# A change to a kernel

A Trainium2 kernel in Tile for eight cores. Each change is traced through the code before it is run; then its result is given, and at the end why.

## The inputs

From the reference program:

~~~python
kernel_name = 'mk_conv_attn_hybrid_d2_conv_nhwc256_r2_eed214'
~~~

The reference program's inputs, by name, type and shape, before any split over the cores:

~~~text
x: bfloat16 [4, 48, 48, 128]
L0_conv_sin: bfloat16 [48, 48, 16]
L0_conv_cos: bfloat16 [48, 48, 16]
L0_conv_mask: bfloat16 [8, 2304, 2304]
L0_conv_Wq: bfloat16 [128, 128]
L0_conv_bq: bfloat16 [128]
L0_conv_Wk: bfloat16 [128, 128]
L0_conv_bk: bfloat16 [128]
L0_conv_Wv: bfloat16 [128, 128]
L0_conv_bv: bfloat16 [128]
L0_conv_dw_w: bfloat16 [5, 5, 1, 128]
L0_conv_dw_b: bfloat16 [128]
L0_conv_Wo: bfloat16 [128, 128]
L0_conv_bo: bfloat16 [128]
L1_attn_Wq: bfloat16 [128, 128]
L1_attn_bq: bfloat16 [128]
L1_attn_Wk: bfloat16 [128, 128]
L1_attn_bk: bfloat16 [128]
L1_attn_Wv: bfloat16 [128, 128]
L1_attn_bv: bfloat16 [128]
L1_ffn_Wr: bfloat16 [128, 8]
L1_ffn_br: bfloat16 [8]
L1_ffn_W1: bfloat16 [8, 128, 256]
L1_ffn_b1: bfloat16 [8, 256]
L1_ffn_W2: bfloat16 [8, 256, 128]
L1_ffn_b2: bfloat16 [8, 128]
L1_ffn_gamma: bfloat16 [128]
L1_ffn_beta: bfloat16 [128]
~~~

## The kernel

This version passes the check below. Parts that the changes do not touch are left out, as marked.

~~~python
import concourse.bass as bass
import concourse.tile as tile
from concourse import mybir
from concourse.masks import make_identity
DT = mybir.dt
BF = DT.bfloat16
F32 = DT.float32
AF = mybir.ActivationFunctionType
ALU = mybir.AluOpType
AX = mybir.AxisListType
GROUPS = [list(range(8))]
NT = 2304
# ... lines 13 to 19 stand in the diff
        "L0_conv_mask": (ax, None, None),
        "L0_conv_Wq": (None, ax),
# ... lines 22 to 35 stand in the diff
    const = tc.sbuf_pool(name="const", bufs=1)
# ... lines 37 to 111 stand in the diff
                tp = ps.tile([128, 6, 128], BF, name="tp", tag="tp")
                for i in range(6):
                    nc.tensor.transpose(tp[:, i, :], xt[b][:, g * 6 + i, :], ident[:])
                nc.scalar.copy(xT[b][:, :, g * 6:(g + 1) * 6], tp[:].rearrange("c i p -> c p i"))
                for s in range(2):
                    nc.vector.bn_stats(st[:, g * 2 + s, :], tp[:, s * 3:(s + 1) * 3, :].rearrange("c i p -> c (i p)"))
            nc.vector.bn_aggr(mv[:, b, :], st[:].rearrange("p a b -> p (a b)"))
        gm = pp.tile([128, 128], F32, name="gm")
        nc.gpsimd.memset(gm[:], 0.25)
        gmv = gm[:].rearrange("p (g f) -> p g f", f=4)
        nc.gpsimd.affine_select(out=gmv, in_=gmv, compare_op=ALU.is_ge, fill=0.0, base=0,
                                pattern=[[-4, 32], [0, 4]], channel_multiplier=1)
# ... lines 124 to 129 left out
        gps = ps.tile([128, 8], F32, name="gps", tag="small")
        nc.tensor.matmul(gps[:], lhsT=gm[:], rhs=me[:].rearrange("p a b -> p (a b)"), start=True, stop=True)
        ga = pp.tile([128, 2, 4], F32, name="ga")
        nc.vector.tensor_copy(ga[:].rearrange("p a b -> p (a b)"), gps[:])
        vr = pp.tile([128, 4], F32, name="vr")
        nc.vector.tensor_mul(vr[:], ga[:, 0, :], ga[:, 0, :])
        nc.vector.tensor_sub(vr[:], ga[:, 1, :], vr[:])
        rs = pp.tile([128, 4], F32, name="rs")
        nc.scalar.activation(rs[:], vr[:], AF.Ln, bias=eps5[:])
        nc.scalar.activation(rs[:], rs[:], AF.Exp, scale=-0.5)
        nmr = pp.tile([128, 4], F32, name="nmr")
        nc.vector.tensor_mul(nmr[:], ga[:, 0, :], rs[:])
        nc.vector.tensor_scalar_mul(nmr[:], nmr[:], -1.0)
# ... lines 143 to 347 stand in the diff
    tn = ct([128, 18, 128], BF, "tn")
    tnT = ct([128, NT], BF, "tnT")
    VB = ct([128, 18, 130], BF, "VB")
    QP = ct([128, 1152], BF, "QP")
    T2o = ct([128, 9, 128], F32, "T2o")
    def small_ln(pool, src, ntile, out_fn, eps, name):
        mvv = pool.tile([128, ntile, 2], F32, name=name + "mv")
        for i in range(ntile):
            stt = pool.tile([128, 6], F32, name=name + "st", tag=name + "st", bufs=4)
            nc.vector.bn_stats(stt[:], src[:, i, :])
            nc.vector.bn_aggr(mvv[:, i, :], stt[:])
        r = pool.tile([128, ntile], F32, name=name + "r")
        nc.scalar.activation(r[:], mvv[:, :, 1], AF.Ln, bias=eps[:])
        nc.scalar.activation(r[:], r[:], AF.Exp, scale=-0.5)
        nm = pool.tile([128, ntile], F32, name=name + "nm")
        nc.vector.tensor_mul(nm[:], mvv[:, :, 0], r[:])
        nc.vector.tensor_scalar_mul(nm[:], nm[:], -1.0)
        for i in range(ntile):
            out_fn(i, nm[:, i:i + 1], r[:, i:i + 1])
    with tc.sbuf_pool(name="p2", bufs=1) as pp, tc.psum_pool(name="p2ps", bufs=2) as ps:
        wqk = pp.tile([128, 3, 128], BF, name="wqk")
        nc.gpsimd.dma_start(out=wqk[:, 0, :], in_=ins["L1_attn_Wq"][:, :])
        nc.gpsimd.dma_start(out=wqk[:, 1, :], in_=ins["L1_attn_Wk"][:, :])
        nc.gpsimd.dma_start(out=wqk[:, 2, :], in_=ins["L1_attn_Wv"][:, :])
        brw = pp.tile([1, 2, 128], BF, name="brw")
        nc.gpsimd.dma_start(out=brw[:, 0, :], in_=ins["L1_attn_bq"][:].unsqueeze(0))
        nc.gpsimd.dma_start(out=brw[:, 1, :], in_=ins["L1_attn_bv"][:].unsqueeze(0))
        wT = pp.tile([128, 2, 128], BF, name="wT")
        tp = ps.tile([128, 2, 128], BF, name="tpw", tag="tp")
        for k in range(2):
            nc.tensor.transpose(tp[:, k, :], wqk[:, k, :], ident[:])
        nc.vector.tensor_copy(wT[:], tp[:])
        gp = ps.tile([128, 128], F32, name="gp", tag="mm")
        nc.tensor.matmul(gp[:], lhsT=wT[:, 0, :], rhs=wT[:, 1, :], start=True, stop=True)
        G = pp.tile([128, 128], BF, name="G")
        nc.vector.tensor_copy(G[:], gp[:])
        bq = pp.tile([128, 1], BF, name="bq")
        bp = ps.tile([128, 1], F32, name="bp", tag="mm")
        nc.tensor.matmul(bp[:], lhsT=brw[:, 0, :], rhs=ones[0:1, 0:1], start=True, stop=True)
        nc.vector.tensor_copy(bq[:], bp[:])
        bp2 = ps.tile([128, 1], F32, name="bp2", tag="mm")
# ... lines 389 to 391 left out
        bvp = ps.tile([128, 128], F32, name="bvp", tag="mm")
        nc.tensor.matmul(bvp[:], lhsT=ones[0:1, :], rhs=brw[:, 1, :], start=True, stop=True)
        bvb = pp.tile([128, 128], F32, name="bvb")
        nc.vector.tensor_copy(bvb[:], bvp[:])
        RL = pp.tile([8, NT], F32, name="RL")
        RB = pp.tile([8, NT], BF, name="RB")
        AT = pp.tile([128, NT], BF, name="AT")
        for g in range(6):
            sl = slice(g * 384, (g + 1) * 384)
            nc.scalar.activation(RL[:, sl], LT[:, sl], AF.Ln)
            nc.scalar.activation(RB[:, sl], RL[:, sl], AF.Exp, scale=-1.0)
            bc = ps.tile([128, 384], F32, name="bc", tag="mm")
            nc.tensor.matmul(bc[:], lhsT=E8[:].rearrange("p a b -> p (a b)"), rhs=RB[:, sl], start=True, stop=True)
            nc.vector.tensor_tensor(AT[:, sl], OT[:, sl], bc[:], ALU.mult)
            tt = ps.tile([128, 3, 128], F32, name="tt", tag="tt")
            for i in range(3):
                k = g * 3 + i
                nc.tensor.matmul(tt[:, i, :], lhsT=AT[:, k * 128:(k + 1) * 128], rhs=wo[:], start=True, stop=True)
            nc.vector.tensor_add(T[:, g * 3:(g + 1) * 3, :], tt[:], XR[:, g * 3:(g + 1) * 3, :])
        def ln1(i, nm, r):
            if i % 2 == 0:
                nc.scalar.activation(tn[:, i, :], T[:, i, :], AF.Identity, bias=nm, scale=r)
            else:
                nc.vector.tensor_scalar(tn[:, i, :], T[:, i, :], r, nm, ALU.mult, ALU.add)
        small_ln(pp, T, 18, ln1, eps5, "l1")
        for g in range(3):
            tp = ps.tile([128, 6, 128], BF, name="tp2", tag="tp")
# ... lines 419 to 427 stand in the diff
            vp = ps.tile([128, 3, 128], F32, name="vp", tag="tt")
            for i in range(3):
# ... lines 430 to 436 stand in the diff
            m = pp.tile([128, 3, 3], F32, name="m")
            for j in range(3):
                q = QP[:, (g * 3 + j) * 128:(g * 3 + j + 1) * 128]
                for c in range(2):
                    a = s1p.tile([128, 1024], F32, name="a")
                    for e in range(2):
                        c0 = c * 1024 + e * 512
                        nc.tensor.matmul(a[:, e * 512:(e + 1) * 512], lhsT=q, rhs=tnT[:, c0:c0 + 512], start=True, stop=True)
                    nc.vector.reduce_max(m[:, j, c:c + 1], a[:], axis=AX.X)
            a = s1p.tile([128, 4, 256], F32, name="a")
            for j in range(3):
                q = QP[:, (g * 3 + j) * 128:(g * 3 + j + 1) * 128]
                nc.tensor.matmul(a[:, j, :], lhsT=q, rhs=tnT[:, 2048:2304], start=True, stop=True)
            nc.vector.reduce_max(m[:, :, 2], a[:, 0:3, :], axis=AX.X)
            m2 = pp.tile([128, 3], F32, name="m2")
            nc.vector.reduce_max(m2[:], m[:], axis=AX.X)
            D = pp.tile([128, 3, 128], BF, name="D")
            for j in range(3):
                nc.vector.tensor_scalar(D[:, j, :], ident[:], m2[:, j:j + 1], -1.0, ALU.mult, ALU.mult)
            P = pp.tile([128, 18, 384], BF, name="P")
            pv = pvp.tile([128, 3, 130], F32, name="pv")
            for i in range(18):
                st = stp.tile([128, 384], F32, name="st")
                nc.tensor.matmul(st[:], lhsT=tnT[:, i * 128:(i + 1) * 128], rhs=QP[:, g * 384:(g + 1) * 384], start=True, stop=False)
                nc.tensor.matmul(st[:], lhsT=ones[:], rhs=D[:].rearrange("p a b -> p (a b)"), start=False, stop=True)
                nc.scalar.activation(P[:, i, :], st[:], AF.Exp)
                for j in range(3):
                    nc.tensor.matmul(pv[:, j, 0:129], lhsT=P[:, i, j * 128:(j + 1) * 128], rhs=VB[:, i, 0:129],
                                     start=(i == 0 and j == 0), stop=i == 17, skip_group_check=True)
            rl = pp.tile([128, 3, 1], F32, name="rl")
            nc.vector.reciprocal(rl[:], pv[:, :, 128:129])
            for j in range(3):
                nc.vector.scalar_tensor_tensor(T2o[:, g * 3 + j, :], pv[:, j, 0:128], rl[:, j, :], T2o[:, g * 3 + j, :], ALU.mult, ALU.add)
    u = ct([128, 9, 128], F32, "u")
    ub = ct([128, 9, 128], BF, "ub")
    uT = ct([128, 1152], BF, "uT")
    with tc.sbuf_pool(name="p4", bufs=1) as pp, tc.psum_pool(name="p4ps", bufs=2) as ps:
        W1 = pp.tile([128, 8, 256], BF, name="W1")
        nc.gpsimd.dma_start(out=W1[:], in_=ins["L1_ffn_W1"][:, :, :].rearrange("e d f -> d e f"))
        W2 = pp.tile([128, 8, 2, 128], BF, name="W2")
        nc.gpsimd.dma_start(out=W2[:], in_=ins["L1_ffn_W2"][:, :, :].rearrange("e (k p) d -> p e k d", p=128))
        b1r = pp.tile([16, 128], BF, name="b1r")
        nc.gpsimd.dma_start(out=b1r[:], in_=ins["L1_ffn_b1"][:, :].rearrange("e (k p) -> (e k) p", p=128))
        b2r = pp.tile([1, 8, 128], BF, name="b2r")
        nc.gpsimd.dma_start(out=b2r[:], in_=ins["L1_ffn_b2"][:, :].unsqueeze(0))
        gbr = pp.tile([1, 2, 128], BF, name="gbr")
        nc.gpsimd.dma_start(out=gbr[:, 0, :], in_=ins["L1_ffn_gamma"][:].unsqueeze(0))
        nc.gpsimd.dma_start(out=gbr[:, 1, :], in_=ins["L1_ffn_beta"][:].unsqueeze(0))
        wrb = pp.tile([128, 8], BF, name="wrb")
        nc.gpsimd.dma_start(out=wrb[:], in_=ins["L1_ffn_Wr"][:, :])
# ... lines 487 to 489 left out
        nc.gpsimd.dma_start(out=brb[:], in_=ins["L1_ffn_br"][:].unsqueeze(0))
        br = pp.tile([1, 8], F32, name="br")
        nc.gpsimd.tensor_copy(br[:], brb[:])
        b1p = ps.tile([128, 16], BF, name="b1p", tag="tp")
        nc.tensor.transpose(b1p[:], b1r[:], ident[0:16, 0:16])
        b1 = pp.tile([128, 8, 2], F32, name="b1")
        nc.vector.tensor_copy(b1[:].rearrange("p a b -> p (a b)"), b1p[:])
        gbp = ps.tile([128, 2, 128], F32, name="gbp", tag="mm")
        for k in range(2):
            nc.tensor.matmul(gbp[:, k, :], lhsT=ones[0:1, :], rhs=gbr[:, k, :], start=True, stop=True)
        gb = pp.tile([128, 2, 128], F32, name="gb")
        nc.vector.tensor_copy(gb[:], gbp[:])
        def ln2(i, nm, r):
            if i % 2 == 0:
                nc.scalar.activation(u[:, i, :], T2o[:, i, :], AF.Identity, bias=nm, scale=r)
            else:
                nc.vector.tensor_scalar(u[:, i, :], T2o[:, i, :], r, nm, ALU.mult, ALU.add)
        small_ln(pp, T2o, 9, ln2, eps5, "l2")
        nc.vector.tensor_copy(ub[:], u[:])
        sp = ps.tile([128, 1], F32, name="sp", tag="mm")
# ... lines 510 to 514 left out
        with tc.collective(replica_groups=GROUPS, shared_outs=[sall[:]], sems=1) as cc:
            (recv,) = cc.sems
            n = cc.remote_dma_broadcast_einops(sall[:], ssum[:], remote_sem=recv, repeat="R p c -> S p R c")
            cc.wait_inc(recv, n, acquire=[sall[:]])
        for g in range(3):
            tp = ps.tile([128, 3, 128], BF, name="tp3", tag="tp")
# ... lines 521 to 531 left out
        nc.tensor.matmul(lp[:], lhsT=onesf[0:1, 0:5], rhs=br[:], start=False, stop=True)
        def softmax(src, np_, w, name, scale=None):
            mxx = pp.tile([np_, 1], F32, name=name + "m")
            nc.vector.reduce_max(mxx[:], src, axis=AX.X)
# ... lines 536 to 538 left out
            nc.scalar.activation(e[:], src, AF.Exp, bias=mxx[:], accum_out=s[:])
# ... lines 540 to 543 left out
        sel = pp.tile([5, 2], F32, name="sel")
        nc.vector.tensor_copy(sel[:, 0:1], identf[0:5, 4:5])
        nc.vector.tensor_scalar(sel[:, 1:2], identf[0:5, 4:5], -float(NT), float(NT), ALU.mult, ALU.add)
        rp = ps.tile([1, 2, 8], F32, name="rp", tag="mm")
        for k in range(2):
            nc.tensor.matmul(rp[:, k, :], lhsT=sel[:, k:k + 1], rhs=rw[:], start=True, stop=True)
# ... lines 550 to 553 left out
        nc.vector.tensor_scalar(sc[:], sc[:], 1440.0, 1.0, ALU.mult, ALU.min)
# ... lines 555 to 560 left out
        wp = ps.tile([128, 2], F32, name="wp", tag="mm")
        nc.tensor.matmul(wp[:], lhsT=onesf[0:1, :], rhs=tw[:], start=True, stop=True)
# ... lines 563 to 569 left out
        for k in range(2):
            e = nc.vector.value_load(mi8[0:1, k:k + 1], min_val=0, max_val=7)
            nc.vector.tensor_copy(W1s[:, k:k + 1, :], W1[:, bass.ds(e, 1), :])
            nc.vector.tensor_copy(b1s[:, k:k + 1, :], b1[:, bass.ds(e, 1), :])
            nc.vector.tensor_scalar_mul(W2s[:, k:k + 1], W2[:, bass.ds(e, 1)], twb[:, k:k + 1])
            nc.vector.tensor_scalar_mul(b2t[:, k:k + 1, :], b2r[:, bass.ds(e, 1), :], twb[0:1, k:k + 1])
        nc.vector.tensor_add(b2s[:], b2t[:, 0, :], b2t[:, 1, :])
        HT = pp.tile([128, 4, 1152], BF, name="HT")
        for g in range(3):
            for f in range(4):
                hp = ps.tile([128, 384], F32, name="hp", tag="hp")
                nc.tensor.matmul(hp[:], lhsT=W1s[:, f // 2, (f % 2) * 128:(f % 2 + 1) * 128], rhs=uT[:, g * 384:(g + 1) * 384], start=True, stop=True)
                nc.scalar.activation(HT[:, f, g * 384:(g + 1) * 384], hp[:], AF.Gelu, bias=b1s[:, f // 2, f % 2:f % 2 + 1])
        R = pp.tile([128, 9, 128], F32, name="R")
        for g in range(3):
            yp = ps.tile([128, 3, 128], F32, name="yp", tag="mm")
            for i in range(3):
# ... lines 587 to 589 left out
                nc.tensor.matmul(yp[:, i, :], lhsT=ones[0:1, :], rhs=b2s[:], start=False, stop=True)
            nc.vector.tensor_add(R[:, g * 3:(g + 1) * 3, :], yp[:], u[:, g * 3:(g + 1) * 3, :])
        Z = pp.tile([128, 9, 128], F32, name="Z")
        def ln3(i, nm, r):
            nc.vector.tensor_scalar(Z[:, i, :], R[:, i, :], r, nm, ALU.mult, ALU.add)
        small_ln(pp, R, 9, ln3, eps5, "l3")
        mine = pp.tile([128, 9, 128], BF, name="mine")
        nc.vector.tensor_mul(Z[:], Z[:], gb[:, 0:1, :].to_broadcast([128, 9, 128]))
        nc.vector.tensor_add(mine[:], Z[:], T2o[:])
        every = pp.tile([128, 8, 1152], BF, name="every")
        with tc.collective(replica_groups=GROUPS, shared_outs=[every[:]], sems=1) as cc:
            (recv,) = cc.sems
            n = cc.remote_dma_broadcast_einops(every[:], mine[:].rearrange("p a b -> p (a b)"), remote_sem=recv, repeat="R p f -> S p R f")
            cc.wait_inc(recv, n, acquire=[every[:]])
        for r in range(8):
# ... lines 605 to 609 stand in the diff
~~~

## The check

Each version is built for the chip and then run in the instruction-level simulator with its race detector on. The run must end, and the outputs must be finite and agree with the reference within bounds. A version can fail by a data race, a semaphore race, a deadlock, NaN or inf, wrong values, a read of memory that it has not written, or a refusal by the build. The simulator fills memory that was never written with NaN and refuses most reads of bytes that still belong to an earlier tile. Tile gives a tile its slot at its first write; tiles of one tag take their slots in the order in which the code first writes them, while other ready work may be reordered; a deadlock over slots is found when the kernel is built. The race detector takes semaphore waits and drains, with what follows from them, as order. Queue order serves between TensorE's matmuls and transposes, except in the row-tile case below; on another engine it does not order a compute instruction's write after an earlier compute instruction's read, whatever the distance. It also counts as data races, when nothing orders them, two engines on one PSUM bank and 32-partition quadrant, reads included; two matmuls from different row tiles of one tiling mode into one bank and quadrant; and two Pool instructions in which different Q7 cores both read or both write the same 16 partitions, the cores being counted from each operand's start partition. A wait on an engine's compute instruction covers its earlier compute instructions. Most reads of SBUF or PSUM bytes last written under another tensor's name are refused, padding included.

## Change 1, to the kernel above

~~~diff
--- before.py
+++ after.py
@@ -13,7 +13,10 @@
 RT = 63
 NTL = 37
 NPAD = RT * NTL
-NKM = 6
+NKM = 4
+NKP = 3
+NQ = 5
+PIECES = [(0, 2016), (2016, 2304)]
 def input_shard_spec():
     ax = ("core_a", "core_b", "hbm")
     return {
@@ -22,14 +25,16 @@
         "L0_conv_Wk": (None, ax),
         "L0_conv_bq": (ax,),
         "L0_conv_bk": (ax,),
+        "L0_conv_Wv": (None, ax),
+        "L0_conv_bv": (ax,),
+        "L0_conv_dw_w": (None, None, None, ax),
+        "L0_conv_dw_b": (ax,),
     }
 def kernel(tc, ins, outs):
     nc = tc.nc
     pid = nc.partition_id()
     half = pid % 2
     bo = pid // 2
-    oth = nc.s_assert_within(pid + 1 - 2 * half, 0, 7)
-    nhalf = nc.s_assert_within(1 - half, 0, 1)
     x = ins["x"]
     xf = x[:, :, :, :].rearrange("b h w c -> (b h w) c")
     outf = outs[0][:, :, :, :].rearrange("b h w c -> (b h w) c")
@@ -37,75 +42,104 @@
     cp = const.__enter__()
     dram = tc.tile_pool(name="dram", bufs=1, space=bass.MemoryType.DRAM)
     dp = dram.__enter__()
-    def ct(shape, dtype, name):
+    def cct(shape, dtype, name):
         return cp.tile(shape, dtype, name=name)
-    ident = ct([128, 128], BF, "ident")
+    ident = cct([128, 128], BF, "ident")
     make_identity(nc, ident[:])
-    identf = ct([128, 128], F32, "identf")
+    identf = cct([128, 128], F32, "identf")
     nc.gpsimd.tensor_copy(identf[:], ident[:])
-    ones = ct([128, 128], BF, "ones")
+    ones = cct([128, 128], BF, "ones")
     nc.gpsimd.memset(ones[:], 1.0)
-    onesf = ct([128, 128], F32, "onesf")
+    onesf = cct([128, 128], F32, "onesf")
     nc.gpsimd.memset(onesf[:], 1.0)
-    eps5 = ct([128, 1], F32, "eps5")
+    eps5 = cct([128, 1], F32, "eps5")
     nc.gpsimd.memset(eps5[:], 1e-5)
-    KM = [ct([128, NT], BF, f"km{j}") for j in range(NKM)]
-    VA = ct([128, 18, 4, 32], BF, "va")
-    QX = ct([128, NPAD], BF, "qx")
-    dmask = ct([128, 4, RT], BF, "dmask")
-    Osb = ct([128, NPAD], BF, "osb")
-    XR = ct([128, 18, 128], F32, "xr")
-    sendO = dp.tile([8, 16, NT], BF, name="sendO")
-    sendL = dp.tile([8, NT], BF, name="sendL")
+    KM = [cct([128, NT], BF, f"km{j}") for j in range(NKM)]
+    KP = [cct([128, 2, NT], BF, f"kp{j}") for j in range(NKP)]
+    Q1 = [cct([128, 2, 2, 32], BF, f"q1{j}") for j in range(NQ)]
+    Q2 = [cct([128, 2, 4, 32], BF, f"q2{j}") for j in range(NQ)]
+    VA = cct([128, 18, 4, 32], BF, "va")
+    C = cct([128, NPAD + 1], BF, "c")
+    QX1 = cct([128, 2, NPAD + 1], BF, "qx1")
+    bm = cct([128, 4], F32, "bm")
+    Osb = cct([128, NPAD], BF, "osb")
+    LPo = cct([128, NT], BF, "LPo")
+    OT = cct([128, NT], BF, "OT")
+    LT = cct([8, NT], BF, "LT")
+    sendP = dp.tile([8, 16, NT], BF, name="sendP")
+    sendO = [dp.tile([8, 16, n1 - n0], BF, name=f"sendO{j}") for j, (n0, n1) in enumerate(PIECES)]
+    sendL = [dp.tile([8, n1 - n0], BF, name=f"sendL{j}") for j, (n0, n1) in enumerate(PIECES)]
     mask = ins["L0_conv_mask"]
-    def load_mask(t):
+    def load_km(t):
         n0 = t * RT
         r = min(RT, NT - n0)
         nc.sync.dma_start(out=KM[t % NKM][65:65 + r, :], in_=mask[0, n0:n0 + r, :])
-    with tc.sbuf_pool(name="pro", bufs=1) as pp, tc.sbuf_pool(name="pro2", bufs=2) as pp2, \
-            tc.psum_pool(name="props", bufs=2) as ps:
-        xt = [pp.tile([128, 18, 128], BF, name=f"xt{b}") for b in range(4)]
+    def load_kp(t):
+        n0 = t * RT
+        for s in range(2):
+            m0 = n0 + 32 * s
+            r = min(32, NT - m0)
+            for p in range(2):
+                nc.sync.dma_start(out=KP[t % NKP][64 * s + 32:64 * s + 32 + r, p, :], in_=mask[0, m0:m0 + r, :])
+    pro = tc.sbuf_pool(name="pro", bufs=1)
+    pp = pro.__enter__()
+    with tc.sbuf_pool(name="pro2", bufs=2) as pp2, tc.psum_pool(name="props", bufs=2) as ps:
+        xt = [pp2.tile([128, 18, 128], BF, name=f"xt{b}", bufs=1) for b in range(4)]
         qs = [nc.sync, nc.scalar, nc.sync, nc.scalar]
         for b in range(4):
             qs[b].dma_start(out=xt[b][:], in_=xf[b * NT:(b + 1) * NT, :].rearrange("(p i) c -> p i c", i=18))
+        sc2 = pp2.tile([128, 2, 18, 16], BF, name="sc2", bufs=1)
+        for k, nm in enumerate(("L0_conv_cos", "L0_conv_sin")):
+            nc.gpsimd.dma_start(out=sc2[:, k], in_=ins[nm][:, :, :].rearrange("h w d -> (h w) d").rearrange("(p i) d -> p i d", i=18))
         wsm = pp.tile([128, 2, 16], BF, name="wsm")
-        nc.gpsimd.dma_start(out=wsm[:, 0, :], in_=ins["L0_conv_Wq"][:, :])
-        nc.gpsimd.dma_start(out=wsm[:, 1, :], in_=ins["L0_conv_Wk"][:, :])
+        nc.scalar.dma_start(out=wsm[:, 0, :], in_=ins["L0_conv_Wq"][:, :])
+        nc.scalar.dma_start(out=wsm[:, 1, :], in_=ins["L0_conv_Wk"][:, :])
+        brow = pp.tile([1, 4, 16], BF, name="brow")
+        for k, nm in enumerate(("L0_conv_bq", "L0_conv_bk", "L0_conv_bv", "L0_conv_dw_b")):
+            nc.scalar.dma_start(out=brow[:, k, :], in_=ins[nm][:].unsqueeze(0))
         wvh = pp.tile([128, 16], BF, name="wvh")
-        nc.gpsimd.dma_start(out=wvh[:], in_=ins["L0_conv_Wv"][:, bass.ds(pid * 16, 16)])
-        sc2 = pp.tile([128, 18, 2, 16], BF, name="sc2")
-        nc.gpsimd.dma_start(out=sc2[:, :, 0, :], in_=ins["L0_conv_cos"][:, :, :].rearrange("h w d -> (h w) d").rearrange("(p i) d -> p i d", i=18))
-        nc.gpsimd.dma_start(out=sc2[:, :, 1, :], in_=ins["L0_conv_sin"][:, :, :].rearrange("h w d -> (h w) d").rearrange("(p i) d -> p i d", i=18))
-        brow = pp.tile([1, 2, 16], BF, name="brow")
-        nc.gpsimd.dma_start(out=brow[:, 0, :], in_=ins["L0_conv_bq"][:].unsqueeze(0))
-        nc.gpsimd.dma_start(out=brow[:, 1, :], in_=ins["L0_conv_bk"][:].unsqueeze(0))
-        WA = pp.tile([128, 4, 16], BF, name="WA")
-        BR = pp.tile([1, 2, 4, 16], BF, name="BR")
+        nc.scalar.dma_start(out=wvh[:], in_=ins["L0_conv_Wv"][:, :])
+        dww = pp.tile([25, 16], BF, name="dww")
+        nc.scalar.dma_start(out=dww[:], in_=ins["L0_conv_dw_w"][:, :, :, :].rearrange("a b o c -> (a b o) c"))
+        WB = pp.tile([128, 2, 4, 2, 4, 16], BF, name="WB")
+        nc.gpsimd.memset(WB[:], 0.0)
+        WVP = pp.tile([128, 4, 2, 4, 16], BF, name="WVP")
+        nc.gpsimd.memset(WVP[:], 0.0)
+        wr4 = pp.tile([128, 2, 2, 16], BF, name="wr4")
+        BR = pp.tile([1, 4, 8, 16], BF, name="BR")
+        br4 = pp.tile([1, 2, 2, 16], BF, name="br4")
         def rot4(dst, src, eng):
-            eng.tensor_copy(dst[:, 0, :], src[:, 0, :])
-            eng.tensor_scalar_mul(dst[:, 2, :], src[:, 1, :], 0.25)
-            for a, s, f in ((1, 0, 1.0), (3, 1, 0.25)):
-                d2 = dst[:, a, :].rearrange("p (i two) -> p i two", two=2)
+            for s, f in ((0, 1.0), (1, 0.25)):
+                eng.tensor_scalar_mul(dst[:, 0, s, :], src[:, s, :], f)
+                d2 = dst[:, 1, s, :].rearrange("p (i two) -> p i two", two=2)
                 s2 = src[:, s, :].rearrange("p (i two) -> p i two", two=2)
                 eng.tensor_scalar_mul(d2[:, :, 0], s2[:, :, 1], -f)
                 eng.tensor_scalar_mul(d2[:, :, 1], s2[:, :, 0], f)
-        rot4(WA, wsm, nc.gpsimd)
-        rot4(BR[:, 0], brow, nc.gpsimd)
-        nc.gpsimd.tensor_copy(BR[:, 1], BR[:, 0])
-        bps = ps.tile([128, 1], F32, name="bps", tag="small")
-        nc.tensor.matmul(bps[:], lhsT=BR[:].rearrange("p a b c -> p (a b c)"), rhs=ones[0:1, 0:1], start=True, stop=True)
-        bcol = pp.tile([128, 1], F32, name="bcol")
-        nc.vector.tensor_copy(bcol[:], bps[:])
-        sc8 = pp.tile([128, 18, 4, 32], BF, name="sc8")
-        nc.gpsimd.tensor_copy(sc8[:], sc2[:].rearrange("p i a d -> p i (a d)").unsqueeze(2).to_broadcast([128, 18, 4, 32]))
-        CS = pp.tile([128, 128, 18], BF, name="CS")
-        for g in range(3):
-            tp = ps.tile([128, 6, 128], BF, name="tp", tag="tp")
-            for i in range(6):
-                nc.tensor.transpose(tp[:, i, :], sc8[:, g * 6 + i].rearrange("p a d -> p (a d)"), ident[:])
-            nc.vector.tensor_copy(CS[:, :, g * 6:(g + 1) * 6], tp[:].rearrange("c i p -> c p i"))
+        rot4(wr4, wsm, nc.vector)
+        rot4(br4, brow, nc.vector)
+        for b in range(4):
+            nc.vector.tensor_copy(WB[:, :, b, :, b, :], wr4[:])
+        for r in range(2):
+            nc.vector.tensor_copy(BR[:, r].rearrange("p (s b) d -> p s b d", s=2), br4[:, r].unsqueeze(2).to_broadcast([1, 2, 4, 16]))
+        nc.vector.tensor_copy(BR[:, 2], brow[:, 2:3, :].to_broadcast([1, 8, 16]))
+        nc.vector.tensor_copy(BR[:, 3], brow[:, 3:4, :].to_broadcast([1, 8, 16]))
+        bps = ps.tile([128, 4], F32, name="bps", tag="small")
+        for k in range(4):
+            nc.tensor.matmul(bps[:, k:k + 1], lhsT=BR[:, k].rearrange("p a b -> p (a b)"), rhs=ones[0:1, 0:1], start=True, stop=True)
+        bcol = pp.tile([128, 5], F32, name="bcol")
+        nc.vector.tensor_copy(bcol[:, 0:4], bps[:])
+        nc.vector.tensor_add(bcol[:, 4:5], bcol[:, 2:3], bcol[:, 3:4])
+        CS = [pp2.tile([128, 128, 18], BF, name=f"CS{k}", bufs=1) for k in range(2)]
+        for k in range(2):
+            sc8 = pp2.tile([128, 18, 8, 16], BF, name="sc8")
+            nc.vector.tensor_copy(sc8[:], sc2[:, k].unsqueeze(2).to_broadcast([128, 18, 8, 16]))
+            for g in range(3):
+                tp = ps.tile([128, 6, 128], BF, name="tp", tag="tp")
+                for i in range(6):
+                    nc.tensor.transpose(tp[:, i, :], sc8[:, g * 6 + i].rearrange("p a d -> p (a d)"), ident[:])
+                nc.scalar.copy(CS[k][:, :, g * 6:(g + 1) * 6], tp[:].rearrange("c i p -> c p i"))
         mv = pp.tile([128, 4, 2], F32, name="mv")
-        xT = [pp.tile([128, 128, 18], BF, name=f"xT{b}") for b in range(4)]
+        xT = [pp2.tile([128, 128, 18], BF, name=f"xT{b}", bufs=1) for b in range(4)]
         for b in range(4):
             st = pp2.tile([128, 6, 6], F32, name="st")
             for g in range(3):
@@ -143,205 +177,223 @@
         xn = pp.tile([128, 4, NT], BF, name="xn")
         for b in range(4):
             nc.vector.tensor_scalar(xn[:, b, :], xT[b][:].rearrange("c p i -> c (p i)"), rs[:, b:b + 1], nmr[:, b:b + 1], ALU.mult, ALU.add)
-        selq = [pp.tile([128, 64], BF, name=f"selq{p}") for p in range(2)]
-        selk = [pp.tile([128, 64], BF, name=f"selk{p}") for p in range(2)]
-        for p in range(2):
-            for sel, o in ((selq, 0), (selk, 32)):
-                nc.gpsimd.memset(sel[p][:], 0.0)
-                for b2 in range(2):
-                    b = 2 * p + b2
-                    for e in range(2):
-                        r0 = b2 * 64 + o + 16 * e
-                        nc.gpsimd.tensor_add(sel[p][:, b * 16:(b + 1) * 16], sel[p][:, b * 16:(b + 1) * 16], ident[:, r0:r0 + 16])
-        T2 = [pp.tile([128, NT], BF, name=f"T2{p}") for p in range(2)]
-        CSf = CS[:].rearrange("c p i -> c (p i)")
-        nc.gpsimd.memset(QX[64:128, :], 1.0)
-        nc.gpsimd.memset(QX[0:64, NT:], 0.0)
+        nc.gpsimd.memset(C[:, NT:], 0.0)
+        nc.gpsimd.memset(QX1[:, :, NT:], 0.0)
         chunks = [(c * 512, min(512, NT - c * 512)) for c in range(5)]
         for c0, cw in chunks:
+            ab = []
+            for r in range(2):
+                pj = ps.tile([128, 512], F32, name=f"pj{r}", tag=f"pj{r}", bufs=1)
+                for b in range(4):
+                    nc.tensor.matmul(pj[:, 0:cw], lhsT=WB[:, r, b].rearrange("p a b d -> p (a b d)"), rhs=xn[:, b, c0:c0 + cw],
+                                     start=b == 0, stop=b == 3)
+                t = pp2.tile([128, 512], F32, name=f"ab{r}")
+                nc.vector.scalar_tensor_tensor(t[:, 0:cw], pj[:, 0:cw], bcol[:, r:r + 1], CS[r][:].rearrange("c p i -> c (p i)")[:, c0:c0 + cw], ALU.add, ALU.mult)
+                ab.append(t)
+            nc.vector.tensor_add(C[:, c0:c0 + cw], ab[0][:, 0:cw], ab[1][:, 0:cw])
+        for p in range(2):
+            for s in range(2):
+                nc.scalar.dma_start(out=QX1[64 * s:64 * s + 32, p, 0:NT], in_=C[32 * p:32 * p + 32, 0:NT])
+        for j in range(NKP):
             for p in range(2):
-                pj = ps.tile([128, 512], F32, name="pj", tag="pj")
-                for b2 in range(2):
-                    nc.tensor.matmul(pj[64 * b2:64 * b2 + 64, 0:cw], lhsT=WA[:].rearrange("p a b -> p (a b)"),
-                                     rhs=xn[:, 2 * p + b2, c0:c0 + cw], start=True, stop=True)
-                nc.vector.scalar_tensor_tensor(T2[p][:, c0:c0 + cw], pj[:, 0:cw], bcol[:], CSf[:, c0:c0 + cw], ALU.add, ALU.mult)
-            pq = ps.tile([64, 512], F32, name="pq", tag="tp")
-            for p in range(2):
-                nc.tensor.matmul(pq[:, 0:cw], lhsT=selk[p][:], rhs=T2[p][:, c0:c0 + cw], start=p == 0, stop=p == 1)
-            nc.scalar.copy(KM[0][0:64, c0:c0 + cw], pq[:, 0:cw])
-            pq2 = ps.tile([64, 512], F32, name="pq2", tag="tp")
-            for p in range(2):
-                nc.tensor.matmul(pq2[:, 0:cw], lhsT=selq[p][:], rhs=T2[p][:, c0:c0 + cw], start=p == 0, stop=p == 1)
-            nc.scalar.copy(QX[0:64, c0:c0 + cw], pq2[:, 0:cw])
+                for s in range(2):
+                    nc.sync.dma_start(out=KP[j][64 * s:64 * s + 32, p, :], in_=C[64 + 32 * p:96 + 32 * p, 0:NT])
+            load_kp(j)
+            nc.scalar.dma_start(out=KM[j][0:64, :], in_=C[64:128, 0:NT])
+            load_km(j)
+        for j in range(NKP, NKM):
+            nc.scalar.dma_start(out=KM[j][0:64, :], in_=C[64:128, 0:NT])
+            load_km(j)
         for j in range(NKM):
             nc.gpsimd.memset(KM[j][64:65, :], -1.0)
-        for j in range(1, NKM):
-            nc.sync.dma_start(out=KM[j][0:64, :], in_=KM[0][0:64, :])
-        for t in range(NKM):
-            load_mask(t)
+        nc.vector.reduce_sum(bm[0:64, :], ident[0:64, 0:64].rearrange("p (b d) -> p b d", d=16), axis=AX.X)
+        nc.vector.reduce_sum(bm[64:128, :], ident[64:128, 64:128].rearrange("p (b d) -> p b d", d=16), axis=AX.X)
+        for j in range(NQ):
+            nc.gpsimd.memset(Q1[j][:], 0.0)
+            nc.gpsimd.memset(Q2[j][:], 0.0)
+            for s in range(2):
+                nc.gpsimd.tensor_copy(Q1[j][64 * s + 32:64 * s + 64].rearrange("p a b n -> p (a b) n"),
+                                      ident[64 * s + 32:64 * s + 64, 64 * s + 32:64 * s + 64].unsqueeze(1).to_broadcast([32, 4, 32]))
+            nc.gpsimd.tensor_copy(Q2[j][64:128, 0], ident[64:128, 65:97].unsqueeze(1).to_broadcast([64, 4, 32]))
+            nc.gpsimd.tensor_copy(Q2[j][64:128, 1, :, 0:31], ident[64:128, 97:128].unsqueeze(1).to_broadcast([64, 4, 31]))
         nc.gpsimd.memset(VA[:], 0.0)
         nc.gpsimd.memset(VA[:, :, :, 16:17], 1.0)
         for b in range(4):
-            pv = ps.tile([128, 18, 16], F32, name="pvv", tag="pj")
+            pv = ps.tile([128, 18, 16], F32, name="pvv", tag="tp")
             for i in range(18):
                 nc.tensor.matmul(pv[:, i, :], lhsT=xn[:, b, i * 128:(i + 1) * 128], rhs=wvh[:], start=True, stop=True)
             nc.scalar.copy(VA[:, :, b, 0:16], pv[:])
-        nc.gpsimd.memset(dmask[:], 0.0)
         for b in range(4):
-            nc.gpsimd.tensor_copy(dmask[64:128, b, :], ident[64:128, 65:128])
-            nc.gpsimd.tensor_add(dmask[0:64, b, 0:16], dmask[0:64, b, 0:16], ident[0:64, b * 16:(b + 1) * 16])
-        dsum = pp.tile([64, 4], F32, name="dsum")
-        nc.vector.reduce_sum(dsum[:], dmask[0:64, :, 0:16], axis=AX.X)
-        nc.gpsimd.tensor_copy(dmask[0:64, :, :], dsum[:].unsqueeze(2).to_broadcast([64, 4, RT]))
-        wv = pp.tile([128, 128], BF, name="wv")
-        nc.gpsimd.dma_start(out=wv[:], in_=ins["L0_conv_Wv"][:, :])
-        wo = ct([128, 128], BF, "wo")
-        nc.gpsimd.dma_start(out=wo[:], in_=ins["L0_conv_Wo"][:, :])
-        rows = pp.tile([1, 3, 128], BF, name="rows")
-        nc.gpsimd.dma_start(out=rows[:, 0, :], in_=ins["L0_conv_bv"][:].unsqueeze(0))
-        nc.gpsimd.dma_start(out=rows[:, 1, :], in_=ins["L0_conv_dw_b"][:].unsqueeze(0))
-        nc.gpsimd.dma_start(out=rows[:, 2, :], in_=ins["L0_conv_bo"][:].unsqueeze(0))
-        dww = pp.tile([25, 128], BF, name="dww")
-        nc.gpsimd.dma_start(out=dww[:], in_=ins["L0_conv_dw_w"][:, :, :, :].rearrange("a b o c -> (a b o) c"))
-        cps = ps.tile([128, 2], F32, name="cps", tag="small")
-        for k in range(2):
-            nc.tensor.matmul(cps[:, k:k + 1], lhsT=rows[:, k, :], rhs=ones[0:1, 0:1], start=True, stop=True)
-        bcols = pp.tile([128, 3], F32, name="bcols")
-        nc.vector.tensor_copy(bcols[:, 0:2], cps[:])
-        nc.vector.tensor_add(bcols[:, 2:3], bcols[:, 0:1], bcols[:, 1:2])
+            nc.gpsimd.tensor_copy(WVP[:, b, :, b, :], wvh[:].unsqueeze(1).to_broadcast([128, 2, 16]))
+        dw8 = pp.tile([25, 8, 16], BF, name="dw8")
+        nc.gpsimd.tensor_copy(dw8[:], dww[:].unsqueeze(1).to_broadcast([25, 8, 16]))
         wps = ps.tile([128, 32], BF, name="wps", tag="small")
-        nc.tensor.transpose(wps[:, 0:25], dww[:], ident[0:25, 0:25])
-        dwT = pp.tile([128, 25], F32, name="dwT")
-        nc.vector.tensor_copy(dwT[:], wps[:, 0:25])
-        DG = pp.tile([128, 25, 128], BF, name="DG")
-        for k in range(25):
-            nc.gpsimd.tensor_scalar_mul(DG[:, k, :], ident[:], dwT[:, k:k + 1])
-        xno = pp.tile([128, NT], BF, name="xno")
-        nc.gpsimd.tensor_copy(xno[:].unsqueeze(1), xn[:, bass.ds(bo, 1), :])
-        VP = pp.tile([128, 52, 52], BF, name="VP")
+        nc.tensor.transpose(wps[:, 0:25], dw8[:].rearrange("p a d -> p (a d)"), ident[0:25, 0:25])
+        dwT = pp.tile([128, 6, 5], F32, name="dwT")
+        nc.gpsimd.memset(dwT[:, 5, :], 0.0)
+        nc.vector.tensor_copy(dwT[:, 0:5, :].rearrange("p a b -> p (a b)"), wps[:, 0:25])
+        DG = pp.tile([128, 3, 5, 64], BF, name="DG")
+        for s in range(2):
+            r = slice(64 * s, 64 * s + 64)
+            for j in range(3):
+                nc.gpsimd.tensor_mul(DG[r, j], ident[r, 64 * s:64 * s + 64].unsqueeze(1).to_broadcast([64, 5, 64]),
+                                     dwT[r, 2 * j + s, :].unsqueeze(2).to_broadcast([64, 5, 64]))
+        VP = pp.tile([128, 53, 52], BF, name="VP")
         nc.gpsimd.memset(VP[:], 0.0)
-        LP = pp.tile([128, NT], BF, name="LP")
+        LPs = pp.tile([128, 1152], BF, name="LPs")
+    def lepe_items(stp):
+        out = []
         for c in range(6):
-            pj = ps.tile([128, 8, 48], F32, name="pj2", tag="pj")
-            nc.tensor.matmul(pj[:].rearrange("p a b -> p (a b)"), lhsT=wv[:], rhs=xno[:, c * 384:(c + 1) * 384], start=True, stop=True)
-            nc.scalar.activation(VP[:, 2 + c * 8:10 + c * 8, 2:50], pj[:], AF.Identity, bias=bcols[:, 0:1])
-        for c in range(6):
-            pj = ps.tile([128, 8, 48], F32, name="pj3", tag="pj")
-            for k in range(25):
-                ky, kx = divmod(k, 5)
-                nc.tensor.matmul(pj[:], lhsT=DG[:, k, :], rhs=VP[:, c * 8 + ky:c * 8 + ky + 8, kx:kx + 48], start=k == 0, stop=k == 24)
-            nc.scalar.activation(LP[:, c * 384:(c + 1) * 384], pj[:].rearrange("p a b -> p (a b)"), AF.Identity, bias=bcols[:, 2:3])
-        LPo = pp.tile([128, NT], BF, name="LPo")
-        nc.gpsimd.tensor_copy(LPo[:, 0:1152], LP[:, bass.ds(half * 1152, 1152)])
-        nc.gpsimd.tensor_copy(LPo[:, 1152:], LP[:, bass.ds(nhalf * 1152, 1152)])
+            box = []
+            def vproj(b, c=c, box=box):
+                if b == 0:
+                    box.append(stp.tile([128, 8, 48], F32, name="lv", tag="st"))
+                pj = box[0]
+                nc.tensor.matmul(pj[:].rearrange("p a b -> p (a b)"), lhsT=WVP[:, b].rearrange("p a b d -> p (a b d)"),
+                                 rhs=xn[:, b, c * 384:(c + 1) * 384], start=b == 0, stop=b == 3)
+                if b == 3:
+                    nc.scalar.activation(VP[0:64, 2 + c * 8:10 + c * 8, 2:50], pj[0:64], AF.Identity, bias=bcol[0:64, 2:3])
+                    nc.scalar.activation(VP[64:128, 1 + c * 8:9 + c * 8, 2:50], pj[64:128], AF.Identity, bias=bcol[64:128, 2:3])
+            out += [lambda b=b, f=vproj: f(b) for b in range(4)]
+        for q in range(3):
+            box = []
+            def conv(k, q=q, box=box):
+                if k == 0:
+                    box.append(stp.tile([128, 8, 48], F32, name="lc", tag="st"))
+                pj = box[0]
+                j, kx = divmod(k, 5)
+                for c in range(2):
+                    y0 = 24 * c + 8 * q + 2 * j
+                    nc.tensor.matmul(pj[64 * c:64 * c + 64], lhsT=DG[:, j, kx, :], rhs=VP[:, y0:y0 + 8, kx:kx + 48], start=k == 0, stop=k == 14)
+                if k == 14:
+                    nc.scalar.activation(LPs[:, q * 384:(q + 1) * 384], pj[:].rearrange("p a b -> p (a b)"), AF.Identity, bias=bcol[:, 4:5])
+            out += [lambda k=k, f=conv: f(k) for k in range(15)]
+        def send():
+            for c in range(2):
+                for b in range(4):
+                    for s in range(2):
+                        nc.sync.dma_start(out=sendP[2 * b + s, :, c * 1152:(c + 1) * 1152], in_=LPs[64 * c + 16 * b:64 * c + 16 * b + 16, :])
+            with tc.collective(replica_groups=GROUPS, shared_outs=[LPo[:]], sems=1) as cc:
+                (recv,) = cc.sems
+                n = cc.remote_dma_broadcast_einops(LPo[:], sendP[:], remote_sem=recv, rearrange="R S c n -> S (R c) n")
+                cc.wait_inc(recv, n, acquire=[LPo[:]])
+        out.append(send)
+        return out
+    def exchange(j):
+        n0, n1 = PIECES[j]
+        for b in range(4):
+            for s in range(2):
+                nc.sync.dma_start(out=sendO[j][2 * b + s], in_=Osb[32 * b:32 * b + 16, n0:n1])
+                nc.sync.dma_start(out=sendL[j][2 * b + s:2 * b + s + 1, :], in_=Osb[32 * b + 16:32 * b + 17, n0:n1])
+        with tc.collective(replica_groups=GROUPS, shared_outs=[OT[:, n0:n1], LT[:, n0:n1]], sems=1) as cc:
+            (recv,) = cc.sems
+            n = cc.remote_dma_broadcast_einops(OT[:, n0:n1], sendO[j][:], remote_sem=recv, rearrange="R S c n -> S (R c) n")
+            n += cc.remote_dma_broadcast_einops(LT[:, n0:n1], sendL[j][:], remote_sem=recv, rearrange="R S n -> S R n")
+            cc.wait_inc(recv, n, acquire=[OT[:, n0:n1], LT[:, n0:n1]])
+    with tc.sbuf_pool(name="pt", bufs=2) as ptp, tc.sbuf_pool(name="mxp", bufs=4) as mp, \
+            tc.psum_pool(name="s1", bufs=2) as s1p, tc.psum_pool(name="stp", bufs=3) as stp, \
+            tc.psum_pool(name="pvp", bufs=1) as pvp:
+        MX, MR, P_, PV_ = {}, {}, {}, {}
+        def build_q(t):
+            n0 = t * RT
+            q1, q2 = Q1[t % NQ], Q2[t % NQ]
+            for s in range(2):
+                r = slice(64 * s, 64 * s + 32)
+                nc.gpsimd.tensor_mul(q1[r], QX1[r, :, n0 + 32 * s:n0 + 32 * s + 32].unsqueeze(2).to_broadcast([32, 2, 2, 32]),
+                                     bm[r, 0:2].unsqueeze(1).unsqueeze(3).to_broadcast([32, 2, 2, 32]))
+            nc.gpsimd.tensor_mul(q2[0:64], C[0:64, n0:n0 + 64].rearrange("p (s n) -> p s n", s=2).unsqueeze(2).to_broadcast([64, 2, 4, 32]),
+                                 bm[0:64, :].unsqueeze(1).unsqueeze(3).to_broadcast([64, 2, 4, 32]))
+        def s1_item(t, c):
+            w = 512 if c < 4 else 256
+            if c == 0:
+                MX[t] = mp.tile([128, 2, 5], F32, name="mx")
+            a = s1p.tile([128, 2, 512], F32, name="s1")
+            for s in range(2):
+                for p in range(2):
+                    nc.tensor.matmul(a[64 * p:64 * p + 64, s, 0:w], lhsT=Q1[t % NQ][64 * s:64 * s + 64, p].rearrange("p b n -> p (b n)"),
+                                     rhs=KP[t % NKP][64 * s:64 * s + 64, p, c * 512:c * 512 + w], start=True, stop=True)
+            nc.vector.reduce_max(MX[t][:, :, c], a[:, :, 0:w], axis=AX.X)
+            if c == 4:
+                MR[t] = mp.tile([128, 2], F32, name="m2")
+                nc.vector.reduce_max(MR[t][:], MX[t][:], axis=AX.X)
+                if t + NKP < NTL:
+                    load_kp(t + NKP)
+        def tr_item(t):
+            tr = stp.tile([2, 128], F32, name="tr", tag="st")
+            nc.tensor.transpose(tr[:], MR[t][:], identf[:])
+            mr = mp.tile([2, 128], BF, name="mr")
+            nc.scalar.copy(mr[:], tr[:])
+            nc.sync.dma_start(out=Q2[t % NQ][64:65].rearrange("o s b n -> o s (b n)"), in_=mr[:])
+        def st_item(t, k):
+            if k == 0:
+                P_[t] = ptp.tile([128, 18, 2, 4, 32], BF, name="P")
+            a = stp.tile([128, 2, 256], F32, name="st")
+            for j in range(2):
+                i = 2 * k + j
+                nc.tensor.matmul(a[:, j, :], lhsT=KM[t % NKM][:, i * 128:(i + 1) * 128], rhs=Q2[t % NQ][:].rearrange("p s b n -> p (s b n)"), start=True, stop=True)
+            nc.scalar.activation(P_[t][:, 2 * k:2 * k + 2].rearrange("p i s b n -> p i (s b n)"), a[:], AF.Exp)
+            if k == 8 and t + NKM < NTL:
+                load_km(t + NKM)
+        def pv_item(t, k):
+            if k == 0:
+                PV_[t] = pvp.tile([128, 2, 32], F32, name="pv")
+            pv = PV_[t]
+            for i in (2 * k, 2 * k + 1):
+                for b in range(4):
+                    nc.tensor.matmul(pv[32 * b:32 * b + 32], lhsT=VA[:, i, b, :], rhs=P_[t][:, i, :, b, :], start=i == 0, stop=i == 17)
+            if k == 8:
+                nc.scalar.copy(Osb[:, t * RT:(t + 1) * RT], pv[:].rearrange("p s n -> p (s n)")[:, 0:RT])
+                if t in PIECE_AT:
+                    exchange(PIECE_AT[t])
+        PIECE_AT = {-(-n1 // RT) - 1: j for j, (n0, n1) in enumerate(PIECES)}
+        LAG = 2
+        build_q(0)
+        build_q(1)
+        lep = lepe_items(stp)
+        with tc.manual_schedule(engines={mybir.EngineType.PE}):
+            fifo = []
+            for t in range(NTL + LAG):
+                if t + 2 < NTL:
+                    build_q(t + 2)
+                for c in range(5):
+                    if t < NTL:
+                        s1_item(t, c)
+                    if c == 1 and 1 <= t <= NTL:
+                        tr_item(t - 1)
+                    if t >= 3:
+                        for _ in range(1):
+                            if lep:
+                                lep.pop(0)()
+                    if t >= LAG:
+                        for k in (2 * c, 2 * c + 1):
+                            if k < 9:
+                                st_item(t - LAG, k)
+                                fifo.append((t - LAG, k))
+                                if len(fifo) > 3:
+                                    pv_item(*fifo.pop(0))
+            while fifo:
+                pv_item(*fifo.pop(0))
+    pro.__exit__(None, None, None)
+    late = tc.sbuf_pool(name="late", bufs=1)
+    lp_ = late.__enter__()
+    def ct(shape, dtype, name):
+        return lp_.tile(shape, dtype, name=name)
+    XR = ct([128, 18, 128], F32, "xr")
+    wo = ct([128, 128], BF, "wo")
+    nc.gpsimd.dma_start(out=wo[:], in_=ins["L0_conv_Wo"][:, :])
+    bor = ct([1, 128], BF, "bor")
+    nc.gpsimd.dma_start(out=bor[:], in_=ins["L0_conv_bo"][:].unsqueeze(0))
+    with tc.sbuf_pool(name="xrp", bufs=1) as pp, tc.psum_pool(name="xrps", bufs=2) as ps:
         xo = pp.tile([128, 18, 128], BF, name="xo")
-        nc.sync.dma_start(out=xo[:, 0:9, :], in_=xf[bass.ds(pid * 1152, 1152), :].rearrange("(i p) c -> p i c", p=128))
-        nc.sync.dma_start(out=xo[:, 9:18, :], in_=xf[bass.ds(oth * 1152, 1152), :].rearrange("(i p) c -> p i c", p=128))
+        nc.gpsimd.dma_start(out=xo[:], in_=xf[bass.ds(bo * NT, NT), :].rearrange("(i p) c -> p i c", p=128))
         for g in range(6):
             pj = ps.tile([128, 3, 128], F32, name="pj4", tag="pj")
             for i in range(3):
                 k = g * 3 + i
                 nc.tensor.matmul(pj[:, i, :], lhsT=LPo[:, k * 128:(k + 1) * 128], rhs=wo[:], start=True, stop=False)
-                nc.tensor.matmul(pj[:, i, :], lhsT=ones[0:1, :], rhs=rows[:, 2, :], start=False, stop=False)
+                nc.tensor.matmul(pj[:, i, :], lhsT=ones[0:1, :], rhs=bor[:], start=False, stop=False)
                 nc.tensor.matmul(pj[:, i, :], lhsT=ident[:], rhs=xo[:, k, :], start=False, stop=True)
             nc.scalar.copy(XR[:, g * 3:(g + 1) * 3, :], pj[:])
-    with tc.sbuf_pool(name="qt", bufs=4) as qp, tc.sbuf_pool(name="pt", bufs=2) as ptp, \
-            tc.sbuf_pool(name="mxp", bufs=4) as mp, \
-            tc.psum_pool(name="s1", bufs=1) as s1p, tc.psum_pool(name="stp", bufs=2) as stp:
-        Q = {}
-        MX = {}
-        def build_q(t):
-            Q[t] = qp.tile([128, 4, RT], BF, name="q")
-            nc.gpsimd.tensor_mul(Q[t][:], QX[:, t * RT:(t + 1) * RT].unsqueeze(1).to_broadcast([128, 4, RT]), dmask[:])
-        def pass1(t):
-            q = Q[t][:].rearrange("p b n -> p (b n)")
-            km = KM[t % NKM]
-            lh = [q[:, 0:126], q[:, 126:252]]
-            MX[t] = mp.tile([126, 2, 4], F32, name="mx")
-            m = MX[t]
-            def item(k):
-                if k in (0, 2):
-                    p = k // 2
-                    a = s1p.tile([126, 1024], F32, name="s1a")
-                    for c in range(2):
-                        nc.tensor.matmul(a[:, c * 512:(c + 1) * 512], lhsT=lh[p], rhs=km[:, c * 512:(c + 1) * 512], start=True, stop=True)
-                    nc.vector.reduce_max(m[:, p, 0:1], a[:], axis=AX.X)
-                elif k in (1, 3):
-                    p = k // 2
-                    a = s1p.tile([126, 512], F32, name="s1b")
-                    nc.tensor.matmul(a[:], lhsT=lh[p], rhs=km[:, 1024:1536], start=True, stop=True)
-                    nc.vector.reduce_max(m[:, p, 1:2], a[:], axis=AX.X)
-                elif k == 4:
-                    a = s1p.tile([126, 2, 512], F32, name="s1a")
-                    for p in range(2):
-                        nc.tensor.matmul(a[:, p, :], lhsT=lh[p], rhs=km[:, 1536:2048], start=True, stop=True)
-                    nc.vector.reduce_max(m[:, :, 2], a[:], axis=AX.X)
-                else:
-                    a = s1p.tile([126, 2, 256], F32, name="s1b")
-                    for p in range(2):
-                        nc.tensor.matmul(a[:, p, :], lhsT=lh[p], rhs=km[:, 2048:2304], start=True, stop=True)
-                    nc.vector.reduce_max(m[:, :, 3], a[:], axis=AX.X)
-                    m2 = mp.tile([126, 2], F32, name="m2")
-                    nc.vector.reduce_max(m2[:], m[:], axis=AX.X)
-                    tr = stp.tile([2, 126], F32, name="tr", tag="st")
-                    nc.tensor.transpose(tr[:], m2[:], identf[0:126, 0:126])
-                    mr = mp.tile([2, 126], BF, name="mr")
-                    nc.scalar.copy(mr[:], tr[:])
-                    nc.sync.dma_start(out=Q[t][64:65].rearrange("o (p b) n -> o p (b n)", p=2), in_=mr[:])
-            return [lambda k=k: item(k) for k in range(6)]
-        def pass2(t):
-            q = Q[t][:].rearrange("p b n -> p (b n)")
-            km = KM[t % NKM]
-            P = ptp.tile([128, 18, 4, RT], BF, name="P")
-            pv = s1p.tile([128, RT], F32, name="pv")
-            def pvm(i):
-                for b in range(4):
-                    nc.tensor.matmul(pv[32 * b:32 * b + 32, :], lhsT=VA[:, i, b, :], rhs=P[:, i, b, :], start=i == 0, stop=i == 17)
-            def item(k):
-                if k <= 4:
-                    nm = 4 if k < 4 else 2
-                    a = stp.tile([128, 4, 256], F32, name="st")
-                    for j in range(nm):
-                        i = 4 * k + j
-                        nc.tensor.matmul(a[:, j, 0:252], lhsT=km[:, i * 128:(i + 1) * 128], rhs=q, start=True, stop=True)
-                    nc.scalar.activation(P[:, 4 * k:4 * k + nm].rearrange("p i b n -> p i (b n)"), a[:, 0:nm, 0:252], AF.Exp)
-                if k >= 1:
-                    for i in range(4 * (k - 1), min(18, 4 * k)):
-                        pvm(i)
-                if k == 5:
-                    nc.scalar.copy(Osb[:, t * RT:(t + 1) * RT], pv[:])
-                    if t + NKM < NTL:
-                        load_mask(t + NKM)
-            return [lambda k=k: item(k) for k in range(6)]
-        build_q(0)
-        build_q(1)
-        LAG = 2
-        for t in range(NTL + LAG):
-            if t + 2 < NTL:
-                build_q(t + 2)
-            i1 = pass1(t) if t < NTL else []
-            i2 = pass2(t - LAG) if t >= LAG else []
-            for k in range(6):
-                if i1:
-                    i1[k]()
-                if i2:
-                    i2[k]()
-    for b in range(4):
-        for s in range(2):
-            S = 2 * b + s
-            for h in range(2):
-                c0 = 1152 * h
-                d0 = 1152 * (h ^ s)
-                eng = nc.sync if h == 0 else nc.scalar
-                eng.dma_start(out=sendO[S, :, d0:d0 + 1152], in_=Osb[32 * b:32 * b + 16, c0:c0 + 1152])
-                eng.dma_start(out=sendL[S:S + 1, d0:d0 + 1152], in_=Osb[32 * b + 16:32 * b + 17, c0:c0 + 1152])
-    OT = ct([128, NT], BF, "OT")
-    LT = ct([8, NT], BF, "LT")
-    with tc.collective(replica_groups=GROUPS, shared_outs=[OT[:], LT[:]], sems=1) as cc:
-        (recv,) = cc.sems
-        n = cc.remote_dma_broadcast_einops(OT[:], sendO[:], remote_sem=recv, rearrange="R S c n -> S (R c) n")
-        n += cc.remote_dma_broadcast_einops(LT[:], sendL[:], remote_sem=recv, rearrange="R S n -> S R n")
-        cc.wait_inc(recv, n, acquire=[OT[:], LT[:]])
     E8 = ct([8, 8, 16], BF, "E8")
     nc.gpsimd.tensor_copy(E8[:], ident[0:8, 0:8].unsqueeze(2).to_broadcast([8, 8, 16]))
     T = ct([128, 18, 128], F32, "T")
@@ -419,9 +471,11 @@
             for i in range(6):
                 nc.tensor.transpose(tp[:, i, :], tn[:, g * 6 + i, :], ident[:])
             nc.scalar.copy(tnT[:, g * 768:(g + 1) * 768], tp[:].rearrange("p a b -> p (a b)"))
+        tnO = pp.tile([128, 1152], BF, name="tnO")
+        nc.vector.tensor_copy(tnO[:], tnT[:, bass.ds(half * 1152, 1152)])
         for g in range(3):
             qp_ = ps.tile([128, 384], F32, name="qp", tag="mm")
-            nc.tensor.matmul(qp_[:], lhsT=G[:], rhs=tnT[:, g * 384:(g + 1) * 384], start=True, stop=True)
+            nc.tensor.matmul(qp_[:], lhsT=G[:], rhs=tnO[:, g * 384:(g + 1) * 384], start=True, stop=True)
             nc.vector.tensor_scalar_add(QP[:, g * 384:(g + 1) * 384], qp_[:], gcol[:])
         nc.gpsimd.memset(VB[:, :, 128:129], 1.0)
         for g in range(6):
@@ -430,7 +484,7 @@
                 k = g * 3 + i
                 nc.tensor.matmul(vp[:, i, :], lhsT=tnT[:, k * 128:(k + 1) * 128], rhs=wqk[:, 2, :], start=True, stop=True)
             nc.scalar.copy(VB[:, g * 3:(g + 1) * 3, 0:128], vp[:])
-        nc.gpsimd.tensor_add(T2o[:], T[:, 0:9, :], bvb[:].unsqueeze(1).to_broadcast([128, 9, 128]))
+        nc.gpsimd.tensor_add(T2o[:], T[:, bass.ds(half * 9, 9), :], bvb[:].unsqueeze(1).to_broadcast([128, 9, 128]))
     with tc.sbuf_pool(name="p3", bufs=2) as pp, tc.psum_pool(name="p3s1", bufs=2) as s1p, \
             tc.psum_pool(name="p3st", bufs=2) as stp, tc.psum_pool(name="p3pv", bufs=1) as pvp:
         for g in range(3):
@@ -605,5 +659,6 @@
             eng = nc.sync if r % 2 == 0 else nc.scalar
             eng.dma_start(out=outf[r * 1152:(r + 1) * 1152, :].rearrange("(i p) c -> p i c", p=128),
                           in_=every[:, r, :].rearrange("p (i c) -> p i c", c=128))
+    late.__exit__(None, None, None)
     dram.__exit__(None, None, None)
     const.__exit__(None, None, None)
~~~

### Trace

1. Hunks in order.
 - Constants: `NKM` 6→4; new `NKP=3`, `NQ=5`, `PIECES`.
 - Sharding: Wv, bv, dw_w and dw_b become per-core slices.
 - Const pool: `KP`, `Q1`, `Q2`, `C`, `QX1`, `bm`; `LPo` moves in; `sendP` and split `sendO`/`sendL` in DRAM.
 - Prologue: `pro` stays open through the main loop; new `WB`, `WVP`, `CS` pair, tags `pj0`/`pj1`.
 - Q/K fill: DMAs from `C`, Pool fills of `Q1`/`Q2`, `DG` in row pairs, `VP` of 53 rows.
 - Main loop: row-tiled `s1_item`, tag `st` shared by scores, `tr`, `lv`, `lc`; PE in manual order; three collectives inside.
 - Tail: pool `late`, XR, dynamic half for `tnO` and `T2o`; `late.__exit__`.

2. Space. Const: KM 18432, KP 27648, Q1 and Q2 3840, VA 4608, C 4664, QX1 9328, Osb 4662, LPo/OT/LT 13824, masks and ones about 1.6K: near 88.6K bytes. `pro` is near 34K (xn 18432, VP 5512). `pro2` is near 65K (xt and xT 36864, CS 9216, sc8 9216, ab 8192). The total of about 188K is under the roughly 208 KiB usable. In the tail, const plus `late` (about 50K) plus p4 (about 56K) is near 194K. PSUM in the loop: `s1` 2×2 banks, `st` 3, `pv` 1, which is 8 of 8. Prologue: tp 2, small 2, pj0 and pj1 2. All fit.

3. Do row tiles of `s1_item` meet in one bank? `a[64 * p:64 * p + 64, s, 0:w]` puts row tile s in its own 2 KiB half of `[128, 2, 512]`, so s=0 and s=1 use different banks. p selects column tiles in different quadrants. At c=4, w=256 leaves the s stride at 512. No collision.

4. Indices. t=36: n0=2268. `load_kp` has r=32 for s=0 and r=min(32, 4)=4 for s=1; the other rows of KP[0] were filled at t=33. QX1 and C are read up to 2268+64=2332 = NPAD+1, whose tail is memset. `load_km` r=36, with the rest held from t=32. Q2 row 64 gets `mr` as (s, b, n), matching MX partition 64p+32b+n. The spare n=31 of s=1 is dropped by `[:, 0:RT]`. Nothing unwritten is read.

5. Rings. Q slot t%5: `s1_item(t)` runs in trip t, `tr_item(t)` in t+1, `st_item(t)` in t+2, `build_q(t+5)` in t+3, later in program order. KM(t+4) is loaded after `st_item(t, 8)` and KP(t+3) after `s1_item(t, 4)`. P has two slots; the fifo delays PV by three items, so st(t+2, 0) comes after pv(t, 8). These are tile accesses that Tile orders.

6. Can tag `st` deadlock? `lc` holds one slot for 15 items, t=3 to 16 overall for the LePE work (24+45+1=70 items at 5 per trip). Two slots remain for `st` and `tr`, each freed by an ACT read that needs no later PE work. Tile takes slots from a free pool, so PE order does not close a cycle.

7. Convolution. VP's upper 64 partitions hold rows shifted by one; `y0 = 24 * c + 8 * q + 2 * j` gives ky=2j for s=0 and 2j+1 for s=1. `dwT[:, 5, :]` is zero for the absent sixth row. The largest y0+8 is 24+16+4+8=52, under 53. `conv` writes two column tiles at full K=128, so there is one row tile. Bias 4 is bv+dw_b, as in the old `bcols[:, 2:3]`. The values agree.

8. Exchange. PIECE_AT gives 31 for 2016 and 36 for 2304, both after the Osb copy of that tile. `sendP[2b+s]` sends natural token order to both halves; the tail picks the half through `tnO` and `T[:, bass.ds(half * 9, 9), :]`. Keys come in natural order, to which attention is indifferent. XR, OT and output rows agree.

9. Pool writes with unequal core mapping. `nc.gpsimd.memset(Q1[j][:], 0.0)` starts at 0, so partitions 96–111 belong to core 6; the copy into `Q1[j][64 * s + 32:...]` for s=1 starts at 96, so core 0 writes them. That is a WAW on one tile, for which Tile records a dependency, as with the old `memset(dmask[:])` followed by `dmask[64:128, ...]`. The Trainium skill's GPSIMD page says Pool program order does not hold different Q7 cores apart, so a semaphore wait has to do it; the dependency supplies that.

10. Pool reads in the same loop. Per j the order is memset Q1, memset Q2, Q1 copy s=0, Q1 copy s=1, two Q2 copies. Q1 copy s=1 reads `ident[96:128, 96:128]` from start 96: cores 0 and 1 read 96–111 and 112–127. The Q2 copies read `ident[64:128, 65:97]` and `ident[64:128, 97:128]` from start 64: cores 2 and 3 read 96–111 and 112–127. The bytes overlap (columns 96 to 127). The check counts two Pool instructions in which different Q7 cores both read the same 16 partitions.

11. Does anything order them? Two reads of `ident` make no Tile dependency. The Q2 copy's WAW wait is on `memset(Q2[j][:])`, which precedes the Q1 copies, so covering that memset's predecessors does not reach Q1 copy s=1. Its output is Q2, disjoint from Q1. No other engine lies between them. The next j's copies wait on later memsets and so cover earlier ones, but within one j the pair stays open, five times over.

12. Were such reads ordered before? The old `selq` reads of `ident` from start 0 preceded `memset(dmask[:])`, on which the `ident[64:128, 65:128]` copy waited; the later DG reads stood behind the `dsum` round trip through VectorE. The removed code therefore had order that the new fill loop lacks. DG in the new code waits on dwT, behind dw8, a Pool instruction after the fills, so DG's reads are not open against them.

13. Weighing: space, indices, banks, slots and values close. The unordered pair of step 10 meets a listed race, on the printed lines, before the main loop starts. How strictly two reads are reported is the remaining doubt. The forecast is a data race at the Q1/Q2 identity fills.

Verdict before the run: it fails with a data race (chance of passing: 42 in 100).

### Result

The version passed the check.

## Why change 1 passed

A near version produced NaN or inf:

~~~text
concourse.bass_interp.WorkerFailure: Worker process crashed during simulation: 1 (exit code 1), 2 (exit code 1), 3 (exit code 1), 4 (exit code 1), 5 (exit code 1), 6 (exit code 1), 7 (exit code 1), 8 (exit code 1)
Worker 1 raised bass_rust.NonfiniteError: dt.float32@st_794_set:[[512, 128], [1, 512]]_acted has 95 nonfinite elements, 0.14495849609375%
(The other workers' errors are in this exception's `raised`, and on stderr.)
~~~

From that version to this one:

~~~diff
--- before.py
+++ after.py
@@ -16,5 +16,5 @@
 NKM = 4
 NKP = 3
-NQ = 4
+NQ = 5
 PIECES = [(0, 2016), (2016, 2304)]
 def input_shard_spec():
~~~

`build_q(t + 2)` opens trip t, ahead of that trip's `st_item(t - LAG, k)` with `LAG = 2`. `Q2` is a fixed list indexed by `t % NQ`, so five indices, t-2 to t+2, are live at once. With `NQ = 5`, `build_q(t + 2)` overwrites the slot of t-3, whose last `st_item` came in trip t-1.

With `NQ = 4`, t+2 and t-2 share a slot. In trip 2, `build_q(4)` rewrites rows 0 to 63 of `Q2[0]` before `st_item(0, 0)` reads it. Row 64 still holds the maxima that `tr_item(0)` sent. Queries of tile 4 are then reduced by the maxima of tile 0, and `AF.Exp` can overflow. The message names a `dt.float32` `st` value of 128 by 512, which is `a` of `st_item`, `[128, 2, 256]`, taken flat, marked `_acted`: 95 of 65536 elements are nonfinite. Which trip it was is not printed.

The deciding rule is Tile's: conflicting accesses to a fixed buffer keep the order in which they are written, so Tile orders this wrong reuse faithfully and no race appears. The old kernel drew `Q[t]` from a pool of four, where a new tile waits for the old one's release.

On a chip. No chip run of this version is shown, and a pass in the simulator leaves that open.

The trace in hindsight. Step 11 went wrong: from "Two reads of `ident` make no Tile dependency" it took that nothing orders the pair. Nothing printed says so. Tile places the waits, and it may also reorder ready work, so the emitted order of the fills was not known; step 11 fixed it from source order and took the missing wait as fact. The core counts in step 10 are right, and the hazard of two cores on the same 16 partitions stands. What keeps this pair apart, a wait or another order, no run shows. The pass shows only that the detector reported nothing there.

Step 5 did visit the true risk and closed it correctly: `st_item(t)` in trip t+2, `build_q(t+5)` in t+3. It did not say that no slot is spare: five are live and `NQ` is five, so one fewer fails, as the near version shows. Step 13 then ranked an assumed absence of order above it. Step 12's account of the old kernel's order holds in source order, but does not prove that the new loop lacks one.

To carry over. When pool tiles are replaced by a fixed list indexed modulo a count, check in source order that each rewrite of a slot comes after its last reader, counting prefetch distance and lag together. A missing wait under Tile needs evidence before it is called a race.
